# A change to a kernel

A Trainium2 kernel in raw Bass. Each change is traced through the code before it is run; then its result is given, and at the end why.

## The inputs

From the reference program:

~~~python
kernel_name = 'mk_gnn_ffn_d1_gnn_r8_6d8924'
_drawn_inputs = setup_inputs
def setup_inputs(seed: int=0):
    np.random.seed(seed)
    _w = jnp.asarray
    def _rec_inputs():
        import jax
        import jax.numpy as jnp
        _gk = jax.random.key(seed)
        x = -0.0003713 + 1 * jax.random.normal(jax.random.fold_in(_gk, 1), (6250, 256), jnp.float32)
        src = jax.random.randint(jax.random.fold_in(_gk, 2), (200000,), 0, 6250, jnp.int32)
        dst = jax.random.randint(jax.random.fold_in(_gk, 3), (200000,), 0, 6250, jnp.int32)
        _o = jnp.argsort(dst, stable=True)
        src = src[_o]
        dst = dst[_o]
        edge_type_8 = jax.random.randint(jax.random.fold_in(_gk, 12), (200000,), 0, 8, jnp.int32)
        return (x, src, dst, edge_type_8)
    x, src, dst, edge_type_8 = _rec_inputs()
    def _L0_gnn_setup():
        import jax, jax.numpy as jnp
        import numpy as np
        N, E, D, R, L = (6250, 31250, 256, 8, 3)
        key = jax.random.key(seed)
        k = jax.random.split(key, 7)
        scale = 1.0 / np.sqrt(D)
        x = jax.random.normal(k[0], (N, D), dtype=jnp.float32)
        edge_index = jax.random.randint(k[1], (2, E), 0, N, dtype=jnp.int64)
        edge_type = jax.random.randint(k[2], (E,), 0, R, dtype=jnp.int64)
        W_rel = jax.random.normal(k[3], (L, R, D, D), dtype=jnp.float32) * scale
        W_root = jax.random.normal(k[4], (L, D, D), dtype=jnp.float32) * scale
        bias = jax.random.normal(k[5], (L, D), dtype=jnp.float32) * 0.02
        return {'x': x, 'edge_index': edge_index, 'edge_type': edge_type, 'W_rel': W_rel, 'W_root': W_root, 'bias': bias}
    _L0_gnn_all = _L0_gnn_setup()
    _L0_gnn_in = {k: v for k, v in _L0_gnn_all.items() if k in ('W_rel', 'W_root', 'bias')}
    del _L0_gnn_all
    def _L0_ffn_setup():
        import jax, jax.numpy as jnp
        import numpy as np
        EPS = 1e-08
        key = jax.random.key(seed)
        kx, kw, kb = jax.random.split(key, 3)
        B, S, K, N = (64, 512, 256, 256)
        x = jax.random.normal(kx, (B, S, K), dtype=jnp.float32)
        bound_w = np.sqrt(6.0 / K) / np.sqrt(1.0 + 5.0)
        weight = jax.random.uniform(kw, (N, K), dtype=jnp.float32, minval=-bound_w, maxval=bound_w)
        bound_b = 1.0 / np.sqrt(K)
        bias = jax.random.uniform(kb, (N,), dtype=jnp.float32, minval=-bound_b, maxval=bound_b)
        return {'x': x, 'weight': weight, 'bias': bias}
    _L0_ffn_all = _L0_ffn_setup()
    _L0_ffn_in = {k: v for k, v in _L0_ffn_all.items() if k in ('weight', 'bias')}
    del _L0_ffn_all
    return {'x': x, 'src': src, 'dst': dst, 'edge_type_8': edge_type_8, 'L0_gnn_W_rel': _L0_gnn_in['W_rel'], 'L0_gnn_W_root': _L0_gnn_in['W_root'], 'L0_gnn_bias': _L0_gnn_in['bias'], 'L0_ffn_weight': _L0_ffn_in['weight'], 'L0_ffn_bias': _L0_ffn_in['bias']}
def setup_inputs(seed=0):
    import zlib
    import numpy as np
    out = dict(_drawn_inputs(seed))
    spreads = {}
    factors = {'L0_gnn_bias': 8.0, 'L0_ffn_bias': 200.0}
    for name, (base, spread) in spreads.items():
        noise = np.random.default_rng([zlib.crc32(name.encode()), seed]).standard_normal(out[name].shape)
        drawn = base * np.exp(spread * noise) if base else spread * noise
        out[name] = jnp.asarray(drawn.astype(out[name].dtype))
    for name, factor in factors.items():
        out[name] = (out[name] * factor).astype(out[name].dtype)
    return out
~~~

## The kernel

This version passes the check below. Parts that the changes do not touch are left out, as marked.

~~~python
from contextlib import ExitStack
import concourse.bass as bass
from concourse import mybir
N, D, E, R, L = 6250, 256, 200000, 8, 3
P = 128
KH = D // P
TILES = -(-N // P)
LAST_ROWS = N - (TILES - 1) * P
NP_ = TILES * P
CH = 3
TE = CH * P
TPG = 9
GROUPS = -(-E // (TE * TPG))
TRIPLES = GROUPS * TPG
CHUNKS = TRIPLES * CH
WIN = 16
SLOTS = P + WIN
BLOCKS = -(-TRIPLES // P)
FULL_BLOCKS = TRIPLES // P
LAST_TRIPLES = TRIPLES - FULL_BLOCKS * P
FULL_TRIPLES = E // TE
TAIL = E - FULL_TRIPLES * TE
BATCH = 3
BATCHES = TPG // BATCH
AHEAD = TPG
NO_TYPE = 1 << 17
META = 12
XC = 6
XCHUNKS = 8
FETCHED = GROUPS // 2 - 1
HALF = P // 2
LOADS = 32
LN_EPS = 1e-5
LOG_EPS = 1e-8
assert TRIPLES == FULL_TRIPLES + 2 and 0 < TAIL < TE and BLOCKS == FULL_BLOCKS + 1 and TILES == XC * XCHUNKS + 1
assert WIN * R == P and GROUPS > TILES and GROUPS == 2 * FETCHED + 2
def gnn_ffn(nc, x, src, dst, etype, w_rel, w_root, gnn_bias, ffn_w, ffn_b, out):
    fp32, bf16 = mybir.dt.float32, mybir.dt.bfloat16
    i32, u32 = mybir.dt.int32, mybir.dt.uint32
    ALU = mybir.AluOpType
    ACT = mybir.ActivationFunctionType
    AX = mybir.AxisListType.X
    DVE, PE, SCALAR = mybir.EngineType.DVE, mybir.EngineType.PE, mybir.EngineType.Activation
    SP = mybir.EngineType.SP
    ds = bass.ds
    tables = [nc.dram_tensor(f"node_table{i}", [NP_, D], fp32, kind="Internal").ap() for i in range(2)]
    span_dram = nc.dram_tensor("triple_span", [2, BLOCKS * P], fp32, kind="Internal").ap()
    meta_dram = nc.dram_tensor("group_meta", [GROUPS, META], i32, kind="Internal").ap()
    place_dram = nc.dram_tensor("group_place", [GROUPS, 3], fp32, kind="Internal").ap()
    end_dram = nc.dram_tensor("tile_end", [TILES, 1], i32, kind="Internal").ap()
    ctx = ExitStack()
    with ctx:
        def sb(name, shape, dt):
            return ctx.enter_context(nc.sbuf_tensor(name, shape, dt))
        def at(name, shape, dt, base, offset=0):
            return nc.alloc_sbuf_tensor_at(name, shape, dt, offset=base + offset)
        def sem(name):
            return ctx.enter_context(nc.semaphore(name))
        rows = sb("rows", [P, TPG * CH * D], fp32)
        acc_at = nc.sbuf_base + (-nc.sbuf_base) % 32
        acc = sb("acc", [P, TILES + 1, D], fp32)
        wrel_at = nc.sbuf_base + (-nc.sbuf_base) % 32
        wrel = sb("wrel", [P, KH, R * D], fp32)
        x_in = at("x_in", [P, TILES, D], fp32, acc_at)
        edge_bytes = BLOCKS * TE * 4
        edges_at = nc.sbuf_base + (-nc.sbuf_base) % 32
        dst_raw = sb("dst_raw", [P, BLOCKS, TE], i32)
        code_f = sb("code_f", [P, BLOCKS, TE], fp32)
        far_idx = at("far_idx", [1, FETCHED * P], i32, edges_at)
        assert FETCHED * P * 4 <= 2 * edge_bytes
        src_raw = at("src_raw", [P, BLOCKS, TE], i32, wrel_at)
        type_raw = at("type_raw", [P, BLOCKS, TE], i32, wrel_at, edge_bytes)
        assert 2 * edge_bytes <= KH * R * D * 4
        src_f = src_raw[:, :, :].bitcast(fp32)
        key_f = dst_raw[:, :, :].bitcast(fp32)
        wroot = sb("wroot", [P, L, KH, D], fp32)
        bias_bc = sb("bias_bc", [P, L, D], fp32)
        fbias_bc = sb("fbias_bc", [P, D], fp32)
        agg = sb("agg", [P, 2 * KH, R, SLOTS], fp32)
        onehot = sb("onehot", [P, BATCHES, BATCH * CH, P], fp32)
        onehot_x = sb("onehot_x", [P, CH, P], fp32)
        idx = sb("idx", [P, TRIPLES, CH], u32)
        key = sb("key", [P, TRIPLES + AHEAD, CH], fp32)
        code = sb("code", [P, TRIPLES, CH], fp32)
        code_x = sb("code_x", [P, CH], fp32)
        far_rows = sb("far_rows", [P, D], fp32)
        rows_x = sb("rows_x", [P, CH * D], fp32)
        sums_x = sb("sums_x", [P, KH, P], fp32)
        in_first = sb("in_first", [P, GROUPS], fp32)
        in_second = sb("in_second", [P, GROUPS], fp32)
        place_bc = sb("place_bc", [P, GROUPS, 3], fp32)
        tile_code = sb("tile_code", [P, TILES * R], fp32)
        node_code = sb("node_code", [P, P], fp32)
        own_place = sb("own_place", [P, 1], fp32)
        iota_i = sb("iota_i", [P, TILES * R], i32)
# ... lines 96 to 139 left out
        banks = [ctx.enter_context(nc.psum_tensor(f"bank{i}", [P, 512], fp32)) for i in range(8)]
# ... lines 141 to 189 left out
        first_stored = sem("first_stored")
        stored = sem("stored")
        rel_loaded = sem("rel_loaded")
        root_loaded = sem("root_loaded")
        biases_loaded = sem("biases_loaded")
        ffn_loaded = sem("ffn_loaded")
        w_ready = sem("w_ready")
        w_transposed = sem("w_transposed")
        w_taken = sem("w_taken")
        far_idx_loaded = sem("far_idx_loaded")
        far_fetched = [[sem(f"far_fetched{l}_{h}") for h in range(2)] for l in range(1, L)]
        far_copied = sem("far_copied")
        gathered = [sem(f"gathered{k}") for k in range(TPG)]
        onehot_ready = sem("onehot_ready")
        seg_ready = sem("seg_ready")
        agg_added = sem("agg_added")
        agg_ready = sem("agg_ready")
        agg_zeroed = sem("agg_zeroed")
        x_tile_loaded = sem("x_tile_loaded")
        xT_ps_ready = sem("xT_ps_ready")
        xT_ready = sem("xT_ready")
        root_ready = sem("root_ready")
        root_used = sem("root_used")
        out_ready = sem("out_ready")
# ... lines 214 to 227 left out
        dve_mark, act_mark = sem("dve_mark"), sem("act_mark")
        sp_mark, pe_mark = sem("sp_mark"), sem("pe_mark")
# ... lines 230 to 244 left out
        FULL_EDGES = FULL_BLOCKS * P * TE
        REST = FULL_TRIPLES - FULL_BLOCKS * P
        block = ctx.enter_context(nc.Block())
        @block.sync
        def _(sp):
            def load_weights(l):
                for h in range(KH):
                    sp.dma_start(wrel[:, h, :].rearrange("p (r e) -> p r e", r=R),
                                 w_rel[ds(l, 1), :, h * P:(h + 1) * P, :].rearrange("o r p e -> (o p) r e")).then_inc(rel_loaded, 16)
            for c, (lo, hi) in enumerate(x_chunks):
                end = min(hi, TILES - 1)
                sp.dma_start(x_in[:, lo:end, :], x_full[:, lo:end, :]).then_inc(x_loaded[c], 16)
            sp.wait_ge(x_padded, 1)
            sp.dma_start(x_in[0:LAST_ROWS, TILES - 1, :], x[(TILES - 1) * P:N, :]).then_inc(x_loaded[-1], 16)
            sp.wait_ge(edges_padded, 2)
            for to, of in ((dst_raw, dst), (type_raw, etype)):
                sp.dma_start(to[:, 0:FULL_BLOCKS, :], of[0:FULL_EDGES].rearrange("(b p e) -> p b e", p=P, e=TE)).then_inc(edges_loaded, 16)
                sp.dma_start(to[0:REST, FULL_BLOCKS, :], of[FULL_EDGES:FULL_TRIPLES * TE].rearrange("(p e) -> p e", e=TE)).then_inc(edges_loaded, 16)
                sp.dma_start(to[REST:REST + 1, FULL_BLOCKS, 0:TAIL], of[FULL_TRIPLES * TE:E].unsqueeze(0)).then_inc(edges_loaded, 16)
            sp.dma_start(dst_raw[REST:REST + 1, FULL_BLOCKS, TAIL:TE], dst[E - (TE - TAIL):E].unsqueeze(0)).then_inc(edges_loaded, 16)
            sp.dma_start(dst_raw[REST + 1:REST + 2, FULL_BLOCKS, :], dst[E - TE:E].unsqueeze(0)).then_inc(edges_loaded, 16)
            sp.dma_start(w_raw[:, :, :], ffn_w.rearrange("(h p) k -> p h k", p=P)).then_inc(ffn_loaded, 16)
            sp.dma_start(bias_bc[:, :, :], gnn_bias.unsqueeze(0).to_broadcast([P, L, D])).then_inc(biases_loaded, 16)
            sp.dma_start(fbias_bc[:, :], ffn_b.unsqueeze(0).to_broadcast([P, D])).then_inc(biases_loaded, 16)
            for c, (lo, hi) in enumerate(x_chunks):
                sp.wait_ge(xn_ready, hi)
                sp.dma_start(tables[0][lo * P:hi * P, :].rearrange("(t p) d -> p t d", p=P), x_in[:, lo:hi, :]).then_inc(first_stored, 16)
            sp.wait_ge(span_taken, 1)
            sp.dma_start(span_dram.rearrange("m (b p) -> (m b) p", p=P), span_rows[:, :]).then_inc(span_stored, 16)
            sp.wait_ge(turned, 11)
            load_weights(0)
            full_groups = src[0:(GROUPS - 2) * TPG * TE].rearrange("(g e) -> g e", e=TPG * TE)
            sp.dma_start(far_idx[:, :].rearrange("o (g e) -> o g e", e=P),
                         full_groups[1::2, TPG * TE - P:TPG * TE].unsqueeze(0)).then_inc(far_idx_loaded, 16)
            for l in range(L):
                sp.dma_start(wroot[:, l, :, :], w_root[ds(l, 1), :, :].rearrange("o (h p) e -> (o p) h e", p=P)).then_inc(root_loaded, 16)
            sp.wait_ge(span_stored, 16)
            for m in range(2):
                sp.dma_start(span9[:, m, :], span_dram[m, 0:TRIPLES].rearrange("(g k) -> g k", k=TPG)).then_inc(span_loaded, 16)
            sp.wait_ge(meta_ready, 1)
            sp.dma_start(meta_dram, g_meta[:, :]).then_inc(meta_stored, 16)
            sp.dma_start(place_dram, g_place[:, :]).then_inc(meta_stored, 16)
            sp.wait_ge(meta_stored, 16 * 2)
            sp.dma_start(meta_row[:, :], meta_dram.rearrange("g m -> (g m)").unsqueeze(0)).then_inc(meta_loaded, 16)
            sp.dma_start(place_bc[:, :, :], place_dram.unsqueeze(0).to_broadcast([P, GROUPS, 3])).then_inc(place_loaded, 16)
            sp.wait_ge(ends_ready, 1)
            sp.dma_start(end_dram, tile_i[:, :]).then_inc(ends_stored, 16)
            sp.wait_ge(ends_stored, 16)
            sp.dma_start(end_row[0:1, 1:TILES + 1], end_dram.rearrange("t o -> (t o)").unsqueeze(0)).then_inc(ends_loaded, 16)
            sp.wait_ge(first_stored, 16 * XCHUNKS)
            def load_tile(g, tile):
                sp.wait_ge(xT_ps_ready, g + 1)
                sp.sem_inc(sp_mark, 1)
                sp.dma_start(x_tile[:, :], tables[0][ds(tile * P, P), :]).then_inc(x_tile_loaded, 16)
            with sp.Fori(0, TILES) as g:
                load_tile(g, g)
            with sp.Fori(TILES, GROUPS) as g:
                load_tile(g, TILES - 1)
            for layer in range(L - 1):
                sp.wait_ge(out_ready, (layer + 1) * GROUPS)
                sp.wait_ge(stored, 16 * TILES * (layer + 1) + 16)
                load_weights(layer + 1)
                sp.wait_ge(far_idx_loaded, 16)
                with sp.Fori(0, FETCHED) as i:
                    sp.wait_ge(far_copied, i * 2 + (layer * 2 * FETCHED + 2))
                    sp.sem_inc(sp_mark, 1)
                    for q in range(P // LOADS):
                        _, nodes = nc.values_load_multi_w_load_instructions(
                            far_idx[0:1, ds(i * P + q * LOADS, LOADS)], engines=[SP], min_val=0, max_val=N - 1,
                            skip_runtime_bounds_check_because="sources are nodes")
                        for m in range(LOADS):
                            p = q * LOADS + m
                            sp.dma_start(far_rows[p:p + 1, :].rearrange("o (a b) -> o a b", a=2),
                                         tables[(layer + 1) % 2][ds(nodes[m], 1), :].rearrange("o (a b) -> o a b", a=2)
                                         ).then_inc(far_fetched[layer][p // HALF], 16)
            sp.wait_ge(out_stored, 16 * TILES + 16)
        @block.gpsimd
        def _(pool):
            count = [0]
            def step(ins):
                count[0] += 1
                ins.then_inc(setup, 1)
                pool.wait_ge(setup, count[0])
            def iota_to(to, of, pattern, base, by_partition):
                step(pool.iota(of, pattern=pattern, base=base, channel_multiplier=by_partition))
                step(pool.tensor_copy(to, of))
            pool.memset(src_raw[:, FULL_BLOCKS, :], 0).then_inc(src_padded, 1)
            pool.memset(dst_raw[:, FULL_BLOCKS, :], 0).then_inc(edges_padded, 1)
            pool.memset(type_raw[:, FULL_BLOCKS, :], NO_TYPE).then_inc(edges_padded, 1)
            step(pool.memset(ident[:, :], 1.0))
            step(pool.affine_select(ident[:, :], ident[:, :], pattern=[[1, P]], compare_op=ALU.is_equal,
                                    fill=0.0, base=0, channel_multiplier=-1))
            pool.tensor_copy(ident_bf[:, :], ident[:, :]).then_inc(ident_ready, 1)
            pool.wait_ge(src_loaded, 16 * 5)
            pool.tensor_copy(src_f, src_raw[:, :, :]).then_inc(src_ready, 1)
            iota_to(tile_code[:, :], iota_i[:, :], [[P * R, TILES], [1, R]], 0, 0)
            iota_to(node_code[:, :], iota_i[:, 0:P], [[R, P]], 0, 0)
            iota_to(own_place[:, :], iota_i[:, 0:1], [[0, 1]], 0, 1)
            iota_to(tile_f[:, 0:1], iota_i[0:TILES, 0:1], [[0, 1]], P, P)
            iota_to(tile_f[:, 1:2], iota_i[0:TILES, 0:1], [[0, 1]], 1, 1)
            iota_to(g_f[:, 0:1], iota_i[0:GROUPS, 0:1], [[0, 1]], 0, 1)
            iota_to(by_tile[:, :], iota_i[0:TILES, 0:GROUPS], [[1, GROUPS]], 1, 0)
            step(pool.iota(iota_i[:, 0:P], pattern=[[1, P]], base=0, channel_multiplier=0))
            pool.sem_inc(iota_ready, 1)
            pool.wait_ge(idx_ready, 1)
            for layer in range(L):
                if layer == 0:
                    pool.wait_ge(first_stored, 16 * XCHUNKS)
                else:
                    pool.wait_ge(stored, 16 * TILES * layer + 16)
                for g in range(GROUPS):
                    for k in range(TPG if g < GROUPS - 1 else TPG - 1):
                        n = layer * TRIPLES + g * TPG + k
                        if n >= TPG:
                            pool.wait_ge(seg_ready, n - TPG + 1)
                        for j in range(CH - 1 if layer and g % 2 and k == TPG - 1 else CH):
                            s = (k * CH + j) * D
                            pool.indirect_dma_start(
                                rows[:, s:s + D], None, tables[layer % 2],
                                bass.IndirectOffsetOnAxis(ap=idx[:, g * TPG + k, j:j + 1], axis=0), bounds_check=NP_ - 1, oob_is_err=False,
                            ).then_inc(gathered[k], 16)
        @block.tensor
        def _(pe):
            pe.sem_inc(xT_ps_ready, 1)
            extras = pe.alloc_register("pe_extras")
            pe.reg_mov(extras, 0)
            owed = pe.alloc_register("pe_owed")
            pe.reg_mov(owed, 0)
            def products(to, of, hot, k=0, hot_k=0):
                for h in range(KH):
                    for j in range(CH):
                        s = (k * CH + j) * D + h * P
                        last = nc.tensor.matmul(to[:, h, :], of[:, s:s + P], hot[:, hot_k * CH + j, :], start=(j == 0), stop=(j == CH - 1))
                return last
            def rows_of(layer, g, k):
                gg = g + layer * GROUPS
                if k < TPG - 1:
                    pe.wait_ge(gathered[k], gg * (16 * CH) + 16 * CH)
                elif layer == 0:
                    with pe.If(g < GROUPS - 1):
                        pe.wait_ge(gathered[k], g * (16 * CH) + 16 * CH)
                        pe.sem_inc(pe_mark, 1)
                else:
                    before = (GROUPS - 1) * 16 * CH + (layer - 1) * 16 * ((GROUPS - 1) * CH - FETCHED)
                    with pe.If(g < GROUPS - 1):
                        with pe.If(g % 2 > 0):
                            pe.wait_ge(gathered[k], g * (16 * CH - 8) + (before + 16 * CH - 8))
                            pe.wait_ge(far_copied, g + ((layer - 1) * 2 * FETCHED + 3))
                            pe.sem_inc(pe_mark, 1)
                        with pe.Else():
                            pe.wait_ge(gathered[k], g * (16 * CH - 8) + (before + 16 * CH))
                            pe.sem_inc(pe_mark, 1)
                        pe.sem_inc(pe_mark, 1)
            def extra_products(layer, g, more):
                with pe.If(more > 0):
                    transform(layer, g + layer * GROUPS)
                    pe.reg_mov(owed, 0)
                    for k in range(TPG):
                        rows_of(layer, g, k)
                    pe.wait_ge(rel_loaded, 32 * (layer + 1))
                    pe.sem_inc(rows_landed, 1)
                    with pe.Fori(0, more):
                        with pe.Fori(0, TPG):
                            with pe.Fori(0, R) as r:
                                done = pe.snap(extras, min_val=0, max_val=1 << 20)
                                pe.wait_ge(onehot_x_ready, done + 1)
                                pe.sem_inc(pe_mark, 1)
                                products(extra_ps, rows_x, onehot_x).then_inc(seg_x_ready, 1)
                                pe.wait_ge(sums_x_ready, done + 1)
                                pe.sem_inc(pe_mark, 1)
                                for h in range(KH):
                                    last = nc.tensor.matmul(extra_out, sums_x[:, h, :], wrel[:, h, ds(r * D, D)],
                                                            start=(h == 0), stop=(h == KH - 1))
                                last.then_inc(out_x_ready, 1)
                                pe.reg_add(extras, extras, 1)
                    pe.sem_inc(pe_mark, 1)
            def turn(gg):
                pe.wait_ge(x_tile_loaded, gg * 16 + 16)
                pe.wait_ge(root_used, gg + 1)
                pe.sem_inc(pe_mark, 1)
                for h in range(KH):
                    last = nc.tensor.transpose(xT_ps[:, h, :], x_tile[:, h * P:(h + 1) * P], ident[:, :])
                last.then_inc(xT_ps_ready, 1)
            def transform(layer, count):
                with pe.If(pe.snap(owed, min_val=0, max_val=1) > 0):
# ... lines 430 to 433 left out
                    def multiply(half):
                        for r in range(R):
                            for h in range(KH):
                                last = nc.tensor.matmul(out_ps, agg[:, half * KH + h, r, 0:P], wrel[:, h, r * D:(r + 1) * D],
                                                        start=(r == 0 and h == 0), stop=(r == R - 1 and h == KH - 1))
                        last.then_inc(out_ready, 1)
                    if isinstance(count, int):
                        multiply((count + 1) % 2)
                    else:
# ... lines 443 to 446 left out
                        pe.sem_inc(pe_mark, 1)
            def group(layer, g, late=None):
                gg = g + layer * GROUPS
                _, (more,) = nc.values_load_multi_w_load_instructions(
                    meta_row[0:1, ds(g * META + (TPG + 2), 1)], engines=[PE], min_val=0, max_val=TILES,
                    skip_runtime_bounds_check_because="a count of tiles")
                extra_products(layer, g, more)
                for k in range(TPG):
                    n = g * TPG + (layer * TRIPLES + k)
                    if k % BATCH == 0:
                        pe.wait_ge(onehot_ready, gg * BATCHES + (k // BATCH + 1))
                    rows_of(layer, g, k)
                    pe.wait_ge(agg_added, n + 1)
                    pe.sem_inc(pe_mark, 1)
                    products(seg[k % 3], rows, onehot[:, k // BATCH, :, :], k, k % BATCH).then_inc(seg_ready, 1)
                    if k == 1:
                        transform(layer, gg)
                        pe.reg_mov(owed, 1)
                    if late and k == TPG // 2:
                        with pe.If(g < late[0]):
                            turn_ended(layer, late[1])
                    if late and k == TPG - 2:
                        with pe.If(g < late[0]):
                            multiply_ended(layer, late[1])
                    if layer == 0 and k == TPG // 2:
                        turn(gg)
                    if layer == 0 and k == TPG - 2:
                        pe.wait_ge(root_loaded, 16 * L)
                        pe.wait_ge(xT_ready, gg + 1)
                        pe.sem_inc(pe_mark, 1)
                        for h in range(KH):
                            last = nc.tensor.matmul(root_ps, xT[:, h, :], wroot[:, 0, h, :], start=(h == 0), stop=(h == KH - 1))
                        last.then_inc(root_ready, 1)
            pe.wait_ge(ident_ready, 1)
            def turn_edges(of, first_bank):
                for j in range(CH):
                    for b in range(FULL_BLOCKS):
                        last = nc.tensor.transpose(banks[first_bank + j][:, b * P:(b + 1) * P], of[:, b, j * P:(j + 1) * P], ident[:, :])
                    last.then_inc(turned, 1)
            def turn_last(of, bank, first):
                for j in range(CH):
                    c = first + j * LAST_TRIPLES
                    last = nc.tensor.transpose(banks[bank][:, c:c + LAST_TRIPLES], of[0:LAST_TRIPLES, FULL_BLOCKS, j * P:(j + 1) * P],
                                               ident[0:LAST_TRIPLES, 0:LAST_TRIPLES])
                return last
# ... lines 492 to 573 left out
        def _(act):
            def sums_of(t):
                return acc[:, ds(t, 1), :].rearrange("p o d -> p (o d)")
# ... lines 577 to 579 left out
            act.dma_start(src_raw[:, 0:FULL_BLOCKS, :], src[0:FULL_EDGES].rearrange("(b p e) -> p b e", p=P, e=TE)).then_inc(src_loaded, 16)
            act.dma_start(src_raw[0:REST, FULL_BLOCKS, :], src[FULL_EDGES:FULL_TRIPLES * TE].rearrange("(p e) -> p e", e=TE)).then_inc(src_loaded, 16)
            act.dma_start(src_raw[REST:REST + 1, FULL_BLOCKS, 0:TAIL], src[FULL_TRIPLES * TE:E].unsqueeze(0)).then_inc(src_loaded, 16)
            act.dma_start(src_raw[REST:REST + 1, FULL_BLOCKS, TAIL:TE], src[E - (TE - TAIL):E].unsqueeze(0)).then_inc(src_loaded, 16)
            act.dma_start(src_raw[REST + 1:REST + 2, FULL_BLOCKS, :], src[E - TE:E].unsqueeze(0)).then_inc(src_loaded, 16)
            for c, (lo, hi) in enumerate(x_chunks):
                act.wait_ge(var_ready, c + 1)
# ... lines 587 to 600 left out
            for a, to in enumerate((code, key)):
                cols = banks[7][:, a * CH * LAST_TRIPLES:(a + 1) * CH * LAST_TRIPLES]
                nc.scalar.copy(to[:, FULL_BLOCKS * P:TRIPLES, :], cols.rearrange("p (j t) -> p t j", j=CH)).then_inc(keys_taken, 1)
            act.wait_ge(biases_loaded, 32)
            act.wait_ge(first_stored, 16 * XCHUNKS)
# ... lines 606 to 612 left out
            act.wait_ge(ends_loaded, 16)
            def group(layer, g, late=None):
                gg = g + layer * GROUPS
                if late:
                    with act.If(g < late[0]):
                        ended(layer, late[1])
                if layer == 0:
                    act.wait_ge(xT_ps_ready, gg + 2)
                    act.sem_inc(act_mark, 1)
                    nc.scalar.copy(xT[:, :, :], xT_ps).then_inc(xT_ready, 1)
                if late and layer < L - 1:
                    with act.If(g < late[0]):
                        next_sums(layer, late[1])
                act.wait_ge(out_ready, gg + 1)
                act.sem_inc(act_mark, 1)
                nc.scalar.copy(agg[:, ds(g % 2 * KH, KH), :, :].rearrange("p h r s -> p (h r s)"),
                               zero_col[:, :].to_broadcast([P, KH * R * SLOTS])).then_inc(agg_zeroed, 1)
            def next_sums(layer, t):
                done = t + layer * TILES
                act.wait_ge(next_ready, done + 1)
                act.sem_inc(act_mark, 1)
                nc.scalar.copy(sums_of(t), next_ps).then_inc(acc_set, 1)
            def ended(layer, t, last=False):
                if layer < L - 1:
                    done = t + layer * TILES
# ... lines 638 to 644 left out
                if not last:
                    with act.If(t < TILES - 2):
                        row = nc.s_assert_within(t * P + P, P, (TILES - 2) * P, skip_runtime_bounds_check_because="the branch is taken where a full tile follows")
                        act.dma_start(xres[:, :], x[ds(row, P), :]).then_inc(x_res_loaded, 16)
                    with act.Else():
                        act.dma_start(xres[0:LAST_ROWS, :], x[(TILES - 1) * P:N, :]).then_inc(x_res_loaded, 16)
# ... lines 651 to 664 left out
                else:
                    row = nc.s_assert_within(t * P, 0, (TILES - 2) * P, skip_runtime_bounds_check_because="the last tile comes behind the loop")
                    act.dma_start(out[ds(row, P), :], res[:, :]).then_inc(out_stored, 16)
            def finish_sums(layer, t, end):
                done = t + layer * TILES
                act.wait_ge(group_done, end + (layer * GROUPS + 2))
                act.wait_ge(stored, done * 16 + 16)
                act.sem_inc(act_mark, 1)
                nc.scalar.activation(new_x[:, :], sums_of(t), ACT.Relu).then_inc(fin_ready, 1)
                act.wait_ge(fin_ready, done + 1)
                act.sem_inc(act_mark, 1)
                act.dma_start(tables[(layer + 1) % 2][ds(t * P, P), :], new_x[:, :]).then_inc(stored, 16)
            for layer in range(L):
                if layer == L - 1:
# ... lines 679 to 702 left out
        def _(dve):
            def sums_of(t):
                return acc[:, ds(t, 1), :].rearrange("p o d -> p (o d)")
            steps = [0]
            def chained(ins):
                steps[0] += 1
                ins.then_inc(prep_step, 1)
                dve.wait_ge(prep_step, steps[0])
            nc.vector.memset(x_in[:, TILES - 1, :], 0.0).then_inc(x_padded, 1)
            nc.vector.memset(eps_col[:, :], LN_EPS)
            nc.vector.memset(zero_col[:, :], 0.0)
            nc.vector.memset(one_row[:, :], 1.0)
            nc.vector.memset(end_row[0:1, 0:1], 0)
            dve.sem_inc(agg_added, 3)
            dve.sem_inc(root_used, 1)
            dve.sem_inc(out_done, 1)
            dve.sem_inc(group_done, 2)
            dve.sem_inc(agg_ready, 1)
            dve.sem_inc(far_copied, 2)
            def statistics(c):
                lo, hi = x_chunks[c]
                dve.wait_ge(x_loaded[c], 32 if c == XCHUNKS - 1 else 16)
                for t in range(lo, hi):
                    last = nc.vector.bn_stats(stats[:, t - lo, :], x_in[:, t, :])
                last.then_inc(stats_ready, 1)
                dve.wait_ge(stats_ready, c + 1)
                for t in range(lo, hi):
                    last = nc.vector.bn_aggr(moments[:, t, :], stats[:, t - lo, :])
                last.then_inc(var_ready, 1)
# ... lines 732 to 743 left out
            for j in range(CH):
                dve.wait_ge(turned, j + 1)
                nc.vector.tensor_copy(idx[:, 0:FULL_BLOCKS * P, j], banks[j][:, :]).then_inc(idx_taken, 1)
            dve.wait_ge(turned, CH + 1)
            nc.vector.tensor_copy(idx[:, FULL_BLOCKS * P:TRIPLES, :],
# ... lines 749 to 801 left out
            def make_onehots(g, b):
                return nc.vector.tensor_tensor(
                    onehot[:, b, :, :], place_ps.unsqueeze(1).to_broadcast([P, BATCH * CH, P]),
                    key[:, ds(g * TPG + b * BATCH, BATCH), :].rearrange("p t c -> p (t c)").unsqueeze(2).to_broadcast([P, BATCH * CH, P]),
                    ALU.is_equal)
# ... lines 807 to 809 left out
            for b in range(BATCHES):
                make_onehots(0, b).then_inc(onehot_ready, 1)
            dve.wait_ge(place_loaded, 16)
            nc.vector.scalar_tensor_tensor(in_first[:, :], place_bc[:, :, 1], own_place[:, :], place_bc[:, :, 2], ALU.is_le, ALU.mult)
            nc.vector.scalar_tensor_tensor(in_second[:, :], place_bc[:, :, 1], own_place[:, :], place_bc[:, :, 2], ALU.is_gt, ALU.mult)
            chained(nc.vector.scalar_tensor_tensor(by_tile[:, :], place_bc[0:TILES, :, 0], tile_f[:, 0:1], by_tile[:, :], ALU.is_lt, ALU.mult))
            chained(nc.vector.tensor_reduce(tile_f[:, 2:3], by_tile[:, :], axis=AX, op=ALU.max))
            chained(nc.vector.tensor_tensor(tile_i[:, :], tile_f[:, 2:3], tile_f[:, 1:2], ALU.max))
            dve.sem_inc(ends_ready, 1)
            dve.wait_ge(meta_loaded, 16)
            dve.wait_ge(ends_loaded, 16)
            def held(g):
                if not isinstance(g, int):
                    dve.sem_inc(dve_mark, 1)
            def extra_tiles(layer, g, first, more):
                gg = g + layer * GROUPS
                with dve.If(more > 0):
                    groups = dve.snap(spread, min_val=0, max_val=1 << 20)
                    dve.wait_ge(rows_landed, groups + 1)
                    dve.wait_ge(group_done, gg + 2)
                    dve.sem_inc(dve_mark, 1)
                    with dve.Fori(0, more) as i:
                        tile = nc.s_assert_within(first + i, 0, TILES - 1, skip_runtime_bounds_check_because="the group's greatest destination lies in the last of these tiles")
                        with dve.Fori(0, TPG * R) as q:
                            k, r = q // R, q % R
                            done = dve.snap(extras, min_val=0, max_val=1 << 20)
                            nc.vector.tensor_copy(rows_x[:, :], rows[:, ds(k * (CH * D), CH * D)]).then_inc(rows_x_ready, 1)
                            nc.vector.tensor_scalar(code_x[:, :], code[:, ds(k + g * TPG, 1), :].rearrange("p o c -> p (o c)"),
                                                    tile_code[:, ds(tile * R + r, 1)], None, ALU.subtract).then_inc(code_x_ready, 1)
                            dve.wait_ge(code_x_ready, done + 1)
                            dve.wait_ge(rows_x_ready, done + 1)
                            dve.sem_inc(dve_mark, 1)
                            nc.vector.tensor_tensor(onehot_x[:, :, :], node_code[:, :].unsqueeze(1).to_broadcast([P, CH, P]),
                                                    code_x[:, :].unsqueeze(2).to_broadcast([P, CH, P]), ALU.is_equal).then_inc(onehot_x_ready, 1)
                            dve.wait_ge(seg_x_ready, done + 1)
                            dve.sem_inc(dve_mark, 1)
                            nc.vector.tensor_copy(sums_x[:, :, :], extra_ps).then_inc(sums_x_ready, 1)
                            dve.wait_ge(out_x_ready, done + 1)
                            dve.sem_inc(dve_mark, 1)
                            nc.vector.tensor_tensor(sums_of(tile), extra_out, sums_of(tile), ALU.add).then_inc(acc_x_added, 1)
                            dve.wait_ge(acc_x_added, done + 1)
                            dve.sem_inc(dve_mark, 1)
                            dve.reg_add(extras, extras, 1)
                    dve.reg_add(spread, spread, 1)
                    dve.sem_inc(dve_mark, 1)
            def take_fetched(layer, g):
                for h in range(2):
                    dve.wait_ge(far_fetched[layer - 1][h], g * (8 * HALF) + 8 * HALF)
                held(g)
                s = (TPG * CH - 1) * D
                nc.vector.tensor_copy(rows[:, s:s + D], far_rows[:, :]).then_inc(far_copied, 2)
            def group(layer, g, late=None):
                gg = g + layer * GROUPS
                if layer == 1 and g % 2 and g < GROUPS - 1:
                    take_fetched(layer, g)
                if layer == L - 1:
                    with dve.If(g < GROUPS - 1):
                        with dve.If(g % 2 > 0):
                            take_fetched(layer, g)
                        dve.sem_inc(dve_mark, 1)
                _, places = nc.values_load_multi_w_load_instructions(
                    meta_row[0:1, ds(g * META, TPG)], engines=[DVE], min_val=0, max_val=P - 1,
                    skip_runtime_bounds_check_because="each was masked to a place in a tile")
                _, (root, first, more) = nc.values_load_multi_w_load_instructions(
                    meta_row[0:1, ds(g * META + TPG, 3)], engines=[DVE], min_val=0, max_val=TILES,
                    skip_runtime_bounds_check_because="a tile or the place behind the last one, a tile, and a count of tiles")
                first = nc.s_assert_within(first, 0, TILES - 1, skip_runtime_bounds_check_because="the tile of a node")
                extra_tiles(layer, g, first, more)
                half = ds(g % 2 * KH, KH)
                dve.wait_ge(agg_zeroed, gg + 1)
                held(g)
                for k in range(TPG):
                    n = g * TPG + (layer * TRIPLES + k)
                    dve.wait_ge(seg_ready, n + 1)
                    dve.wait_ge(agg_added, n + 3)
                    held(g)
                    window = agg[:, half, :, ds(places[k], WIN)]
                    nc.vector.tensor_tensor(window, seg[k % 3].rearrange("p h (r w) -> p h r w", r=R), window, ALU.add).then_inc(agg_added, 1)
                    if k % BATCH == BATCH - 1:
                        make_onehots(g + 1, k // BATCH).then_inc(onehot_ready, 1)
                    if late and k < BATCH:
                        with dve.If(g < late[0]):
                            if k == 0:
                                dve.wait_ge(group_done, late[0] + (layer * GROUPS + 1))
                            (normalise, magnitudes, scaled)[k](late[1])
                    if late and k == TPG - 1:
                        with dve.If(g < late[0]):
                            result(late[1])
                dve.wait_ge(agg_added, g * TPG + (layer * TRIPLES + TPG + 3))
                held(g)
                nc.vector.tensor_tensor(agg[:, half, :, 0:WIN], agg[:, half, :, 0:WIN], agg[:, half, :, P:SLOTS], ALU.add).then_inc(agg_ready, 1)
                dve.wait_ge(group_done, gg + 2)
                if layer == 0:
                    dve.wait_ge(root_ready, gg + 1)
                    held(g)
                    nc.vector.tensor_tensor(sums_of(root), root_ps, sums_of(root), ALU.add).then_inc(root_used, 1)
                    dve.wait_ge(root_used, gg + 2)
                dve.wait_ge(out_ready, gg + 1)
                held(g)
                nc.vector.scalar_tensor_tensor(sums_of(first), out_ps, in_first[:, ds(g, 1)], sums_of(first), ALU.mult, ALU.add)
                nc.vector.scalar_tensor_tensor(sums_of(first + 1), out_ps, in_second[:, ds(g, 1)], sums_of(first + 1),
                                               ALU.mult, ALU.add).then_inc(group_done, 1)
            def link(t, k, ins):
                ins.then_inc(dve_step, 1)
                dve.wait_ge(dve_step, t * 7 + (k + 1))
                dve.sem_inc(dve_mark, 1)
# ... lines 916 to 937 left out
            def scaled(t):
                link(t, 1, nc.vector.tensor_scalar(mag[:, :], mag[:, :], LOG_EPS, None, ALU.add))
                link(t, 2, nc.vector.reduce_max(mmax[:, 0:1], mag[:, :], AX))
                link(t, 3, nc.vector.reciprocal(mmax[:, 1:2], mmax[:, 0:1]))
                nc.vector.tensor_scalar(mag[:, :], mag[:, :], mmax[:, 1:2], None, ALU.mult).then_inc(mag_ready, 1)
                link(t, 4, nc.vector.tensor_tensor(x1[:, :], x1[:, :], fbias_bc[:, :], ALU.add))
            def result(t):
# ... lines 945 to 951 left out
            def tile_end(t):
                normalise(t)
                magnitudes(t)
                scaled(t)
                result(t)
# ... lines 957 to 964 left out
            with dve.Fori(1, TILES) as t:
# ... lines 966 to 970 left out
                with dve.Else():
                    dve.wait_ge(group_done, end + ((L - 1) * GROUPS + 2))
                    dve.sem_inc(dve_mark, 1)
                    tile_end(t - 1)
# ... lines 975 to 977 left out
_INS = ["x", "src", "dst", "edge_type_8", "L0_gnn_W_rel", "L0_gnn_W_root", "L0_gnn_bias", "L0_ffn_weight", "L0_ffn_bias"]
_OUTS = [((N, D), "float32")]
def kernel(**inputs):
# ... lines 981 to 986 left out
    for name in _INS:
        a = _np.ascontiguousarray(inputs[name])
        arrays[f"in_{name}_dram"] = a
        args.append(nc.dram_tensor(f"in_{name}_dram", a.shape, _mybir.dt.from_np(a.dtype), kind="ExternalInput").ap())
    for i, (shape, dtype) in enumerate(_OUTS):
        dt = _mybir.dt.from_np(_np.dtype(dtype))
        args.append(nc.dram_tensor(f"out_{i}_dram", shape, dt, kind="ExternalOutput").ap())
# ... lines 994 to 998 left out
~~~

## The check

Each version is built for the chip and then run in the instruction-level simulator with its race detector on. The run must end, and the outputs must be finite and agree with the reference within bounds. A version can fail by a data race, a semaphore race, a deadlock, NaN or inf, wrong values, a read of memory that it has not written, or a refusal by the build. The simulator fills memory that was never written with NaN and refuses most reads of bytes that still belong to an earlier tile. The race detector takes semaphore waits and drains, with what follows from them, as order. Queue order serves between TensorE's matmuls and transposes, except in the row-tile case below; on another engine it does not order a compute instruction's write after an earlier compute instruction's read, whatever the distance. It also counts as data races, when nothing orders them, two engines on one PSUM bank and 32-partition quadrant, reads included; two matmuls from different row tiles of one tiling mode into one bank and quadrant; and two Pool instructions in which different Q7 cores both read or both write the same 16 partitions, the cores being counted from each operand's start partition. A wait on an engine's compute instruction covers its earlier compute instructions. Most reads of SBUF or PSUM bytes last written under another tensor's name are refused, padding included.

## Change 1, to the kernel above

~~~diff
--- before.py
+++ after.py
@@ -27,16 +27,18 @@
 META = 12
 XC = 6
 XCHUNKS = 8
-FETCHED = GROUPS // 2 - 1
-HALF = P // 2
+FETCHED = GROUPS - 1
+TAILS = ((TPG - 2, 1, 4), (TPG - 2, CH - 1, 4), (TPG - 1, 0, 8), (TPG - 1, 1, 16), (TPG - 1, CH - 1, 32))
 LOADS = 32
+ROW_BYTES = D * 4
+ROW_SHIFT = 10
 LN_EPS = 1e-5
 LOG_EPS = 1e-8
 assert TRIPLES == FULL_TRIPLES + 2 and 0 < TAIL < TE and BLOCKS == FULL_BLOCKS + 1 and TILES == XC * XCHUNKS + 1
-assert WIN * R == P and GROUPS > TILES and GROUPS == 2 * FETCHED + 2
+assert WIN * R == P and GROUPS > TILES and ROW_BYTES == 1 << ROW_SHIFT
 def gnn_ffn(nc, x, src, dst, etype, w_rel, w_root, gnn_bias, ffn_w, ffn_b, out):
     fp32, bf16 = mybir.dt.float32, mybir.dt.bfloat16
-    i32, u32 = mybir.dt.int32, mybir.dt.uint32
+    i32, u32, u8 = mybir.dt.int32, mybir.dt.uint32, mybir.dt.uint8
     ALU = mybir.AluOpType
     ACT = mybir.ActivationFunctionType
     AX = mybir.AxisListType.X
@@ -44,6 +46,7 @@
     SP = mybir.EngineType.SP
     ds = bass.ds
     tables = [nc.dram_tensor(f"node_table{i}", [NP_, D], fp32, kind="Internal").ap() for i in range(2)]
+    table_bytes = [t.rearrange("n d -> (n d)").bitcast(u8).unsqueeze(0) for t in tables]
     span_dram = nc.dram_tensor("triple_span", [2, BLOCKS * P], fp32, kind="Internal").ap()
     meta_dram = nc.dram_tensor("group_meta", [GROUPS, META], i32, kind="Internal").ap()
     place_dram = nc.dram_tensor("group_place", [GROUPS, 3], fp32, kind="Internal").ap()
@@ -66,8 +69,8 @@
         edges_at = nc.sbuf_base + (-nc.sbuf_base) % 32
         dst_raw = sb("dst_raw", [P, BLOCKS, TE], i32)
         code_f = sb("code_f", [P, BLOCKS, TE], fp32)
-        far_idx = at("far_idx", [1, FETCHED * P], i32, edges_at)
-        assert FETCHED * P * 4 <= 2 * edge_bytes
+        far_at = at("far_at", [2, FETCHED, LOADS], i32, edges_at)
+        assert FETCHED * LOADS * 4 <= 2 * edge_bytes
         src_raw = at("src_raw", [P, BLOCKS, TE], i32, wrel_at)
         type_raw = at("type_raw", [P, BLOCKS, TE], i32, wrel_at, edge_bytes)
         assert 2 * edge_bytes <= KH * R * D * 4
@@ -83,7 +86,6 @@
         key = sb("key", [P, TRIPLES + AHEAD, CH], fp32)
         code = sb("code", [P, TRIPLES, CH], fp32)
         code_x = sb("code_x", [P, CH], fp32)
-        far_rows = sb("far_rows", [P, D], fp32)
         rows_x = sb("rows_x", [P, CH * D], fp32)
         sums_x = sb("sums_x", [P, KH, P], fp32)
         in_first = sb("in_first", [P, GROUPS], fp32)
@@ -196,9 +198,10 @@
         w_ready = sem("w_ready")
         w_transposed = sem("w_transposed")
         w_taken = sem("w_taken")
-        far_idx_loaded = sem("far_idx_loaded")
-        far_fetched = [[sem(f"far_fetched{l}_{h}") for h in range(2)] for l in range(1, L)]
-        far_copied = sem("far_copied")
+        far_at_loaded = sem("far_at_loaded")
+        far_at_ready = sem("far_at_ready")
+        far_in_eighth = [sem(f"far_in_eighth{l}") for l in range(L)]
+        far_in_ninth = [[sem(f"far_in_ninth{l}_{h}") for h in range(2)] for l in range(L)]
         gathered = [sem(f"gathered{k}") for k in range(TPG)]
         onehot_ready = sem("onehot_ready")
         seg_ready = sem("seg_ready")
@@ -272,10 +275,14 @@
             sp.wait_ge(span_taken, 1)
             sp.dma_start(span_dram.rearrange("m (b p) -> (m b) p", p=P), span_rows[:, :]).then_inc(span_stored, 16)
             sp.wait_ge(turned, 11)
+            full_groups = src[0:FETCHED * TPG * TE].rearrange("(o g e) -> o g e", o=1, e=TPG * TE)
+            m = 0
+            for i, (k, j, n) in enumerate(TAILS):
+                end = (k * CH + j + 1) * P
+                q, m = (1, 0) if i == len(TAILS) - 1 else (0, m)
+                sp.dma_start(far_at[q:q + 1, :, m:m + n], full_groups[:, :, end - n:end]).then_inc(far_at_loaded, 16)
+                m += n
             load_weights(0)
-            full_groups = src[0:(GROUPS - 2) * TPG * TE].rearrange("(g e) -> g e", e=TPG * TE)
-            sp.dma_start(far_idx[:, :].rearrange("o (g e) -> o g e", e=P),
-                         full_groups[1::2, TPG * TE - P:TPG * TE].unsqueeze(0)).then_inc(far_idx_loaded, 16)
             for l in range(L):
                 sp.dma_start(wroot[:, l, :, :], w_root[ds(l, 1), :, :].rearrange("o (h p) e -> (o p) h e", p=P)).then_inc(root_loaded, 16)
             sp.wait_ge(span_stored, 16)
@@ -296,27 +303,45 @@
                 sp.wait_ge(xT_ps_ready, g + 1)
                 sp.sem_inc(sp_mark, 1)
                 sp.dma_start(x_tile[:, :], tables[0][ds(tile * P, P), :]).then_inc(x_tile_loaded, 16)
-            with sp.Fori(0, TILES) as g:
-                load_tile(g, g)
-            with sp.Fori(TILES, GROUPS) as g:
-                load_tile(g, TILES - 1)
-            for layer in range(L - 1):
-                sp.wait_ge(out_ready, (layer + 1) * GROUPS)
-                sp.wait_ge(stored, 16 * TILES * (layer + 1) + 16)
-                load_weights(layer + 1)
-                sp.wait_ge(far_idx_loaded, 16)
-                with sp.Fori(0, FETCHED) as i:
-                    sp.wait_ge(far_copied, i * 2 + (layer * 2 * FETCHED + 2))
+            def starts_of(g, q, n):
+                _, starts = nc.values_load_multi_w_load_instructions(
+                    far_at[q:q + 1, ds(g, 1), 0:n].rearrange("q g m -> q (g m)"), engines=[SP], min_val=0, max_val=(N - 1) * ROW_BYTES,
+                    skip_runtime_bounds_check_because="sources are nodes")
+                return starts
+            def fetch(layer, g):
+                def tail(i, starts, landed):
+                    k, j, n = TAILS[i]
+                    s = (k * CH + j) * D
+                    for p, start in zip(range(P - n, P), starts):
+                        sp.dma_start(rows[p:p + 1, s:s + D].bitcast(u8), table_bytes[layer % 2][:, ds(start, ROW_BYTES)]).then_inc(landed, 16)
+                few = starts_of(g, 0, LOADS)
+                if layer or not isinstance(g, int):
+                    sp.wait_ge(seg_ready, g * TPG + (layer * TRIPLES - 1))
                     sp.sem_inc(sp_mark, 1)
-                    for q in range(P // LOADS):
-                        _, nodes = nc.values_load_multi_w_load_instructions(
-                            far_idx[0:1, ds(i * P + q * LOADS, LOADS)], engines=[SP], min_val=0, max_val=N - 1,
-                            skip_runtime_bounds_check_because="sources are nodes")
-                        for m in range(LOADS):
-                            p = q * LOADS + m
-                            sp.dma_start(far_rows[p:p + 1, :].rearrange("o (a b) -> o a b", a=2),
-                                         tables[(layer + 1) % 2][ds(nodes[m], 1), :].rearrange("o (a b) -> o a b", a=2)
-                                         ).then_inc(far_fetched[layer][p // HALF], 16)
+                tail(0, few[0:4], far_in_eighth[layer])
+                tail(1, few[4:8], far_in_eighth[layer])
+                if layer or not isinstance(g, int):
+                    sp.wait_ge(seg_ready, g * TPG + layer * TRIPLES)
+                    sp.sem_inc(sp_mark, 1)
+                tail(2, few[8:16], far_in_ninth[layer][0])
+                tail(3, few[16:32], far_in_ninth[layer][0])
+                tail(4, starts_of(g, 1, LOADS), far_in_ninth[layer][1])
+            load_tile(0, 0)
+            sp.wait_ge(far_at_ready, 1)
+            fetch(0, 0)
+            load_tile(1, 1)
+            with sp.Fori(1, TILES - 1) as g:
+                fetch(0, g)
+                load_tile(g + 1, g + 1)
+            with sp.Fori(TILES - 1, FETCHED) as g:
+                fetch(0, g)
+                load_tile(g + 1, TILES - 1)
+            for layer in range(1, L):
+                sp.wait_ge(out_ready, layer * GROUPS)
+                load_weights(layer)
+                sp.wait_ge(stored, 16 * TILES * layer + 16)
+                with sp.Fori(0, FETCHED) as g:
+                    fetch(layer, g)
             sp.wait_ge(out_stored, 16 * TILES + 16)
         @block.gpsimd
         def _(pool):
@@ -357,11 +382,12 @@
                         n = layer * TRIPLES + g * TPG + k
                         if n >= TPG:
                             pool.wait_ge(seg_ready, n - TPG + 1)
-                        for j in range(CH - 1 if layer and g % 2 and k == TPG - 1 else CH):
+                        for j in range(CH):
                             s = (k * CH + j) * D
+                            own = P - sum(n for *at, n in TAILS if at == [k, j] and g < FETCHED)
                             pool.indirect_dma_start(
-                                rows[:, s:s + D], None, tables[layer % 2],
-                                bass.IndirectOffsetOnAxis(ap=idx[:, g * TPG + k, j:j + 1], axis=0), bounds_check=NP_ - 1, oob_is_err=False,
+                                rows[0:own, s:s + D], None, tables[layer % 2],
+                                bass.IndirectOffsetOnAxis(ap=idx[0:own, g * TPG + k, j:j + 1], axis=0),
                             ).then_inc(gathered[k], 16)
         @block.tensor
         def _(pe):
@@ -380,20 +406,15 @@
                 gg = g + layer * GROUPS
                 if k < TPG - 1:
                     pe.wait_ge(gathered[k], gg * (16 * CH) + 16 * CH)
-                elif layer == 0:
-                    with pe.If(g < GROUPS - 1):
-                        pe.wait_ge(gathered[k], g * (16 * CH) + 16 * CH)
+                if k == TPG - 2:
+                    with pe.If(g < FETCHED):
+                        pe.wait_ge(far_in_eighth[layer], g * (16 * 8) + 16 * 8)
                         pe.sem_inc(pe_mark, 1)
-                else:
-                    before = (GROUPS - 1) * 16 * CH + (layer - 1) * 16 * ((GROUPS - 1) * CH - FETCHED)
-                    with pe.If(g < GROUPS - 1):
-                        with pe.If(g % 2 > 0):
-                            pe.wait_ge(gathered[k], g * (16 * CH - 8) + (before + 16 * CH - 8))
-                            pe.wait_ge(far_copied, g + ((layer - 1) * 2 * FETCHED + 3))
-                            pe.sem_inc(pe_mark, 1)
-                        with pe.Else():
-                            pe.wait_ge(gathered[k], g * (16 * CH - 8) + (before + 16 * CH))
-                            pe.sem_inc(pe_mark, 1)
+                if k == TPG - 1:
+                    with pe.If(g < FETCHED):
+                        pe.wait_ge(gathered[k], g * (16 * CH) + (layer * FETCHED + 1) * (16 * CH))
+                        for h, n in ((0, 24), (1, LOADS)):
+                            pe.wait_ge(far_in_ninth[layer][h], g * (16 * n) + 16 * n)
                         pe.sem_inc(pe_mark, 1)
             def extra_products(layer, g, more):
                 with pe.If(more > 0):
@@ -718,7 +739,6 @@
             dve.sem_inc(out_done, 1)
             dve.sem_inc(group_done, 2)
             dve.sem_inc(agg_ready, 1)
-            dve.sem_inc(far_copied, 2)
             def statistics(c):
                 lo, hi = x_chunks[c]
                 dve.wait_ge(x_loaded[c], 32 if c == XCHUNKS - 1 else 16)
@@ -816,6 +836,8 @@
             chained(nc.vector.tensor_reduce(tile_f[:, 2:3], by_tile[:, :], axis=AX, op=ALU.max))
             chained(nc.vector.tensor_tensor(tile_i[:, :], tile_f[:, 2:3], tile_f[:, 1:2], ALU.max))
             dve.sem_inc(ends_ready, 1)
+            dve.wait_ge(far_at_loaded, 16 * len(TAILS))
+            nc.vector.tensor_single_scalar(far_at[:, :, :], far_at[:, :, :], ROW_SHIFT, ALU.arith_shift_left).then_inc(far_at_ready, 1)
             dve.wait_ge(meta_loaded, 16)
             dve.wait_ge(ends_loaded, 16)
             def held(g):
@@ -852,21 +874,8 @@
                             dve.reg_add(extras, extras, 1)
                     dve.reg_add(spread, spread, 1)
                     dve.sem_inc(dve_mark, 1)
-            def take_fetched(layer, g):
-                for h in range(2):
-                    dve.wait_ge(far_fetched[layer - 1][h], g * (8 * HALF) + 8 * HALF)
-                held(g)
-                s = (TPG * CH - 1) * D
-                nc.vector.tensor_copy(rows[:, s:s + D], far_rows[:, :]).then_inc(far_copied, 2)
             def group(layer, g, late=None):
                 gg = g + layer * GROUPS
-                if layer == 1 and g % 2 and g < GROUPS - 1:
-                    take_fetched(layer, g)
-                if layer == L - 1:
-                    with dve.If(g < GROUPS - 1):
-                        with dve.If(g % 2 > 0):
-                            take_fetched(layer, g)
-                        dve.sem_inc(dve_mark, 1)
                 _, places = nc.values_load_multi_w_load_instructions(
                     meta_row[0:1, ds(g * META, TPG)], engines=[DVE], min_val=0, max_val=P - 1,
                     skip_runtime_bounds_check_because="each was masked to a place in a tile")
~~~

### Trace

1. Hunks in order.
 - Constants: `FETCHED` goes from 28 to `GROUPS - 1`; `HALF` goes; `TAILS`, `ROW_BYTES`, `ROW_SHIFT` and `u8` come.
 - `table_bytes`: a byte view of both node tables.
 - `far_at` [2, FETCHED, 32] i32 replaces `far_idx` over `dst_raw`; `far_rows` goes.
 - Semaphores: six leave; `far_at_loaded`, `far_at_ready`, three `far_in_eighth` and six `far_in_ninth` come.
 - SP setup: five loads of `far_at`, ahead of `load_weights(0)`.
 - SP loops: `fetch` writes tails straight into `rows`; `load_tile` is interleaved; `load_weights(layer)` moves ahead of the `stored` wait.
 - Pool: gathers `rows[0:own]`; the `bounds_check` and `oob_is_err` arguments go.
 - PE: `rows_of` gets new waits.
 - DVE: `take_fetched` and the `far_copied` increments go; a shift of `far_at` comes.

2. Constants. TE = 384 and a group has 3456 edges, so GROUPS = ceil(57.87) = 58, TRIPLES = 522 and FETCHED = 57. FULL_TRIPLES is 520 and TAIL is 320, so the first assert holds. `ROW_BYTES == 1 << ROW_SHIFT` is 1024 = 1024. `src[0:FETCHED * TPG * TE]` is 196992 elements, inside E.

3. `far_at` loads. Does every byte get written? For i = 0..3, q = 0 and m runs 0, 4, 8, 16 with n = 4, 4, 8, 16, filling columns 0..31. For i = 4, q = 1, m = 0, n = 32. All 57 rows of both partitions are written under this name. It occupies 57 * 32 * 4 = 7296 bytes, inside the 7680 of `dst_raw`. The earlier readers of `dst_raw` stand behind `sp.wait_ge(turned, 11)`, which also stood ahead of the old `far_idx` load over the same address, there on partition 0. Instructions that read the columns for partition 0 also read partition 1, and the transposes that feed `turned` take both. Some DVE preparation lines are left out; the printed lines show no later user of `dst_raw`.

4. Do the loaded edges match the partitions? `end = (k * CH + j + 1) * P`, so the last n of chunk (k, j) are loaded. The transposes put edge j*128 + p of a triple on partition p, and the slot is `(k * CH + j) * D`. `zip(range(P - n, P), starts)` therefore gives partition P-n the first loaded edge. For (8, 2, 32) these are edges 3424..3455 on partitions 96..127. The mapping is right.

5. The shift. `dve.wait_ge(far_at_loaded, 16 * len(TAILS))` waits for 80, the full count of five DMAs, so no partial count can meet it. Could the result be inexact? The greatest is 6249 * 1024 = 6398976, below 2^24, so neither raw bits nor fp32 would lose it. The Trainium skill names logical shifts as exact in raw-bit mode, and names an arithmetic left shift among the ALU's shifts. Operand and output are the same elements in place, on two partitions from 0. `far_at_ready` is incremented by that instruction, and SP waits for it before its first `starts_of`. Does the DVE wait close a cycle? SP reaches these loads after `span_taken` and `turned`, both of which precede this point in DVE's preparation: the one-hots already used the keys. SP's later `ends_ready` is given just before the wait. No cycle.

6. The fetch operands. `table_bytes[...][:, ds(start, ROW_BYTES)]` is [1, 1024] u8, ending at most at 6400000 of 6422528 bytes. The destination `rows[p:p+1, s:s+D].bitcast(u8)` is also [1, 1024]. Dtypes agree, so there is no cast on the SP queue. Register use: 32 values are loaded, used, then another 32; the old loop likewise loaded 32 while the previous list still had its name. `far_at[q:q+1, ds(g, 1), 0:n]` merges a dimension of size one.

7. Write-after-read on `rows`. Product n raises `seg_ready` to n + 1. For group g, slot 7 was last read by n = 9(g-1) + 7, so the count is 9g - 1: the wait is `g * TPG + (layer * TRIPLES - 1)`. Slot 8 needs 9g, which is the second wait. Layer 0, g = 1: 8 and 9. Layer 0, g = 56: 503 and 504. Layer 1, g = 0: 521 and 522, where group 57's slot 7 is n = 520 and slot 8 is n = 521. All exact. DVE's reads of `rows` in `extra_tiles` go through `rows_x_ready` into `onehot_x_ready`, which PE awaits before its ordinary products; so `seg_ready` covers them too.

8. Pool against SP on the same slot. `own` is 124, 124, 120, 112, 96 at the five chunks for g < 57; SP writes exactly the remaining partitions. In group 57 Pool writes all 128 of slot 7. It waits for `seg_ready` 520 - 8 = 512, product 511, slot 7 of group 56, which PE issued after `far_in_eighth`. SP's next write there waits for 521, behind PE's wait on that gather. Ordered both ways. Without `bounds_check`, are indices in range? Triples 0..520 are gathered; triple 520's last 64 places were loaded from `src`, so each index is below N.

9. PE's counts. `far_in_eighth`: 8 DMAs of 16 give 128 per group, matching `g * (16 * 8) + 16 * 8`. `far_in_ninth`: 24 and 32 DMAs give 384 and 512; the last value is 57 * 512 = 29184, near the old 28672. `gathered[8]`: 57 groups of 48 per layer, and the wait is 48 * (layer * 57 + g + 1). Can increments of group g + 1 meet the wait of group g? SP issues them only after `seg_ready` of the product behind that wait. Each layer also has its own semaphores. In group 57, slot 8 is read without a new gather, holding group 56's finite rows, as the skipped gather there already implied; its bytes were landed under group 56's waits.

10. Deadlock in layer 0. SP order: load_tile(0), fetch(0), load_tile(1), then fetch(g), load_tile(g+1). load_tile(1) needs `xT_ps_ready` 2, from group 0's `turn` at k = 4, which needs only tile 0. Group 1's slot 7 needs fetch(1), which awaits `seg_ready` 8, then 9, from group 0. Middle trip g = 30: group 30's turn uses tile 30 from trip 29; load_tile(31) waits for 32, which that turn gives. Tiles: 0, 1, 2..48, then tile 48 for groups 49..57, 58 loads in all. It closes.

11. The layer boundary. `load_weights(layer)` no longer waits for `stored`. What did that guard? `wrel` is read by `multiply` and `extra_products`; `out_ready` at layer * 58 follows group 57's multiply, and TensorE issue order puts the others before it. `stored` still stands before the fetches, with the same value 16 * 49 * layer + 16, so the table is complete. Layer 1 cannot raise `out_ready` to 59 or write more of `stored` before SP passes, because slot 7 of its group 0 needs SP's fetch. Parts of `transform` and the PE layer loop are left out; the old code took the same `out_ready` value.

12. Table reuse. Layer 1 writes `tables[0]` after its own `group_done`; PE had by then awaited every layer 0 fetch and tile load through `far_in_*` and `x_tile_loaded`. Removed waits on `far_copied` guarded only `far_rows` and the copied chunk, both gone from the printed code.

13. Weighing. No fault was found. The riskiest new access is SP's direct write into `rows` beside Pool's gathers and PE's reads, closed by the two `seg_ready` waits in `fetch`. What remains open is whether the builder takes the byte view and the int32 shift. A pass is forecast.

Verdict before the run: it passes the check (chance of passing: 79 in 100).

### Result

The version passed the check. It also gave the right result on a Trainium2 chip.

## Why change 1 passed

A near version read memory that it had not written, or went out of bounds:

~~~text
RuntimeError: Attempt to read data for sbuf tensor far_at_50 (id: 12) accessed memory that's potentially conflicting with
  - dst_raw (line 57, 
~~~

From that version to this one:

~~~diff
--- before.py
+++ after.py
@@ -29,5 +29,5 @@
 XCHUNKS = 8
 FETCHED = GROUPS - 1
-TAILS = ((TPG - 2, CH - 1, 4), (TPG - 1, 0, 8), (TPG - 1, 1, 16), (TPG - 1, CH - 1, 32))
+TAILS = ((TPG - 2, 1, 4), (TPG - 2, CH - 1, 4), (TPG - 1, 0, 8), (TPG - 1, 1, 16), (TPG - 1, CH - 1, 32))
 LOADS = 32
 ROW_BYTES = D * 4
@@ -315,16 +315,16 @@
                     for p, start in zip(range(P - n, P), starts):
                         sp.dma_start(rows[p:p + 1, s:s + D].bitcast(u8), table_bytes[layer % 2][:, ds(start, ROW_BYTES)]).then_inc(landed, 16)
-                few = starts_of(g, 0, sum(n for _, _, n in TAILS[:-1]))
+                few = starts_of(g, 0, LOADS)
                 if layer or not isinstance(g, int):
                     sp.wait_ge(seg_ready, g * TPG + (layer * TRIPLES - 1))
                     sp.sem_inc(sp_mark, 1)
-                tail(0, few[0:TAILS[0][2]], far_in_eighth[layer])
+                tail(0, few[0:4], far_in_eighth[layer])
+                tail(1, few[4:8], far_in_eighth[layer])
                 if layer or not isinstance(g, int):
                     sp.wait_ge(seg_ready, g * TPG + layer * TRIPLES)
                     sp.sem_inc(sp_mark, 1)
-                few = few[TAILS[0][2]:]
-                tail(1, few[0:TAILS[1][2]], far_in_ninth[layer][0])
-                tail(2, few[TAILS[1][2]:], far_in_ninth[layer][0])
-                tail(3, starts_of(g, 1, LOADS), far_in_ninth[layer][1])
+                tail(2, few[8:16], far_in_ninth[layer][0])
+                tail(3, few[16:32], far_in_ninth[layer][0])
+                tail(4, starts_of(g, 1, LOADS), far_in_ninth[layer][1])
             load_tile(0, 0)
             sp.wait_ge(far_at_ready, 1)
@@ -409,10 +409,10 @@
                 if k == TPG - 2:
                     with pe.If(g < FETCHED):
-                        pe.wait_ge(far_in_eighth[layer], g * (16 * TAILS[0][2]) + 16 * TAILS[0][2])
+                        pe.wait_ge(far_in_eighth[layer], g * (16 * 8) + 16 * 8)
                         pe.sem_inc(pe_mark, 1)
                 if k == TPG - 1:
                     with pe.If(g < FETCHED):
                         pe.wait_ge(gathered[k], g * (16 * CH) + (layer * FETCHED + 1) * (16 * CH))
-                        for h, n in ((0, TAILS[1][2] + TAILS[2][2]), (1, TAILS[3][2])):
+                        for h, n in ((0, 24), (1, LOADS)):
                             pe.wait_ge(far_in_ninth[layer][h], g * (16 * n) + 16 * n)
                         pe.sem_inc(pe_mark, 1)
~~~

The weak point is the in-place shift, which reads all of `far_at`: `nc.vector.tensor_single_scalar(far_at[:, :, :], far_at[:, :, :], ROW_SHIFT, ALU.arith_shift_left)`. `far_at` lies over `dst_raw`, and by the stated check most reads of bytes last written under another tensor's name are refused. So the loads must fill all 32 columns in both partitions.

In the passing version the `TAILS` entries for partition 0 have sizes 4, 4, 8 and 16, which sum to 32. The last entry fills the 32 columns of partition 1. The entry `(TPG - 2, 1, 4)` is what completes the row.

The near version has only 4, 8 and 16 there, a sum of 28. With the load loop that this change prints, columns 28 to 31 of partition 0 then stay `dst_raw` bytes in each of the 57 groups. Its message names a read of `far_at` conflicting with `dst_raw`, which fits those columns. The reader is likely the shift, since the message as printed names no instruction. The near version's own fetch takes only the first 28 starts, so the stale columns would not become addresses. That makes harm on a chip unlikely (not run).

The wait `dve.wait_ge(far_at_loaded, 16 * len(TAILS))`, here 80, orders the five loads before the shift.

The trace in hindsight. The forecast was right. Step 3 decided it: it counted columns 0..31 on partition 0 and all 32 on partition 1, "written under this name", the condition that the near version breaks with 28. Step 5 completes it with the full count of 80 for five DMAs. Step 13 ranked the direct writes into `rows` as riskiest, and steps 7 and 8 close those with 9g - 1 and 9g. Steps 3 and 11 rest in part on left-out DVE preparation lines, `transform` and the PE layer loop. The result settles the doubts left open in step 13: the builder takes the byte view and the int32 shift, and both give right values, on the chip too.

To carry over. When a new tensor is laid over an older one and filled by several partial loads, sum the loaded columns per partition and compare the sum with the widest later read, even where the surplus values are never used.
